# Attention output projection: `wo` divided by its row maxima before the high/low split, the row scale moved onto the attention operand, and the narrow term made conditional on a flag

A Trainium2 kernel in raw Bass, reviewed for correctness before it was run.

## The reference

~~~python
import numpy as np
import jax
import jax.numpy as jnp
def _softmax(x, axis=-1):
    return jax.nn.softmax(x, axis=axis)
def _gelu(x):
    return jax.nn.gelu(x, approximate=True)
def _silu(x):
    return jax.nn.silu(x)
def _sigmoid(x):
    return jax.nn.sigmoid(x)
def _layernorm(x, axis=-1, eps=1e-05):
    m = jnp.mean(x, axis=axis, keepdims=True)
    v = jnp.var(x, axis=axis, keepdims=True)
    return (x - m) / jnp.sqrt(v + eps)
def _scatter_add(tgt, idx, src, axis=0):
    return tgt.at[idx].add(src)
def _segment_sum(src, seg, n):
    return jax.ops.segment_sum(src, seg, n)
kernel_name = 'mk_seq_preln_d1_jaxref_r4_7fe4c6'
def setup_inputs(seed: int=0):
    np.random.seed(seed)
    _w = jnp.asarray
    def _L0_attn_setup():
        import jax, jax.numpy as jnp
        import numpy as np
        D_MODEL, N_HEADS, D_FF = (256, 16, 1024)
        SCALE = 0.1
        NUM_BITS = 8
        LEVELS = 1 << NUM_BITS
        HALF = LEVELS // 2
        MAX_EXP = 4
        EPS = 1e-05
        def pow2_weight(key, shape, max_exp=MAX_EXP):
            k1, k2 = jax.random.split(key)
            sign = jax.random.randint(k1, shape, -1, 2).astype(jnp.float32)
            e = jax.random.randint(k2, shape, max_exp, max_exp + 4).astype(jnp.float32)
            return sign * jnp.exp2(-e)
        def _layernorm(x, g, b):
            mu = jnp.mean(x, axis=-1, keepdims=True)
            var = jnp.var(x, axis=-1, keepdims=True)
            return (x - mu) * jax.lax.rsqrt(var + EPS) * g + b
        def _lookup_act(x):
            grid = (jnp.arange(LEVELS, dtype=jnp.float32) - HALF) * SCALE
            table = jax.nn.gelu(grid)
            idx = jnp.clip(jnp.round(x / SCALE).astype(jnp.int32) + HALF, 0, LEVELS - 1)
            return table[idx]
        def _linear_attention(x, wq, wk, wv, wo):
            B, S, D = x.shape
            H, Dh = (N_HEADS, D // N_HEADS)
            q = (x @ wq).reshape(B, S, H, Dh)
            k = (x @ wk).reshape(B, S, H, Dh)
            v = (x @ wv).reshape(B, S, H, Dh)
            phi_q = jax.nn.elu(q) + 1.0
            phi_k = jax.nn.elu(k) + 1.0
            kv = jnp.einsum('bshd,bshe->bhde', phi_k, v)
            z = jnp.sum(phi_k, axis=1)
            num = jnp.einsum('bshd,bhde->bshe', phi_q, kv)
            den = jnp.einsum('bshd,bhd->bsh', phi_q, z)[..., None] + 1e-06
            out = (num / den).reshape(B, S, D)
            return out @ wo
        key = jax.random.key(seed)
        ks = jax.random.split(key, 8)
        x = jax.random.normal(ks[0], (4, 512, D_MODEL), dtype=jnp.float32)
        return {'x': x, 'ln1_g': jnp.ones((D_MODEL,), jnp.float32), 'ln1_b': jnp.zeros((D_MODEL,), jnp.float32), 'wq': pow2_weight(ks[1], (D_MODEL, D_MODEL)), 'wk': pow2_weight(ks[2], (D_MODEL, D_MODEL)), 'wv': pow2_weight(ks[3], (D_MODEL, D_MODEL)), 'wo': pow2_weight(ks[4], (D_MODEL, D_MODEL)), 'ln2_g': jnp.ones((D_MODEL,), jnp.float32), 'ln2_b': jnp.zeros((D_MODEL,), jnp.float32), 'w1': pow2_weight(ks[5], (D_MODEL, D_FF)), 'w2': pow2_weight(ks[6], (D_FF, D_MODEL))}
    _L0_attn_in = _L0_attn_setup()
    def _L0_ffn_setup():
        import jax, jax.numpy as jnp
        import numpy as np
        B, S, K, N = (8, 2048, 256, 256)
        key = jax.random.key(seed)
        k1, k2, k3, k4 = jax.random.split(key, 4)
        x = jax.random.normal(k1, (B, S, K), dtype=jnp.float32)
        CB = jnp.clip(jnp.round(jax.random.normal(k2, (N, K), dtype=jnp.float32) * 42.0), -127.0, 127.0)
        SCB = jax.random.uniform(k3, (N,), dtype=jnp.float32, minval=0.5, maxval=2.0)
        bias = jax.random.normal(k4, (N,), dtype=jnp.float32) * 0.02
        return {'x': x, 'CB': CB, 'SCB': SCB, 'bias': bias}
    _L0_ffn_in = _L0_ffn_setup()
    _d = {'L0_attn_x': _L0_attn_in['x'], 'L0_attn_ln1_g': _L0_attn_in['ln1_g'], 'L0_attn_ln1_b': _L0_attn_in['ln1_b'], 'L0_attn_wq': _L0_attn_in['wq'], 'L0_attn_wk': _L0_attn_in['wk'], 'L0_attn_wv': _L0_attn_in['wv'], 'L0_attn_wo': _L0_attn_in['wo'], 'L0_attn_ln2_g': _L0_attn_in['ln2_g'], 'L0_attn_ln2_b': _L0_attn_in['ln2_b'], 'L0_attn_w1': _L0_attn_in['w1'], 'L0_attn_w2': _L0_attn_in['w2'], 'L0_ffn_CB': _L0_ffn_in['CB'], 'L0_ffn_SCB': _L0_ffn_in['SCB'], 'L0_ffn_bias': _L0_ffn_in['bias']}
    _x0 = _d['L0_attn_x']
    _d['L0_attn_x'] = jax.random.normal(jax.random.fold_in(jax.random.key(seed), 1), (2, 4096, 256), dtype=_x0.dtype)
    del _x0
    return _d
def reference(L0_attn_x, L0_attn_ln1_g, L0_attn_ln1_b, L0_attn_wq, L0_attn_wk, L0_attn_wv, L0_attn_wo, L0_attn_ln2_g, L0_attn_ln2_b, L0_attn_w1, L0_attn_w2, L0_ffn_CB, L0_ffn_SCB, L0_ffn_bias):
    def _L0_attn_ref(x, ln1_g, ln1_b, wq, wk, wv, wo, ln2_g, ln2_b, w1, w2):
        import jax, jax.numpy as jnp
        import numpy as np
        D_MODEL, N_HEADS, D_FF = (256, 16, 1024)
        SCALE = 0.1
        NUM_BITS = 8
        LEVELS = 1 << NUM_BITS
        HALF = LEVELS // 2
        MAX_EXP = 4
        EPS = 1e-05
        def pow2_weight(key, shape, max_exp=MAX_EXP):
            k1, k2 = jax.random.split(key)
            sign = jax.random.randint(k1, shape, -1, 2).astype(jnp.float32)
            e = jax.random.randint(k2, shape, max_exp, max_exp + 4).astype(jnp.float32)
            return sign * jnp.exp2(-e)
        def _layernorm(x, g, b):
            mu = jnp.mean(x, axis=-1, keepdims=True)
            var = jnp.var(x, axis=-1, keepdims=True)
            return (x - mu) * jax.lax.rsqrt(var + EPS) * g + b
        def _lookup_act(x):
            grid = (jnp.arange(LEVELS, dtype=jnp.float32) - HALF) * SCALE
            table = jax.nn.gelu(grid)
            idx = jnp.clip(jnp.round(x / SCALE).astype(jnp.int32) + HALF, 0, LEVELS - 1)
            return table[idx]
        def _linear_attention(x, wq, wk, wv, wo):
            B, S, D = x.shape
            H, Dh = (N_HEADS, D // N_HEADS)
            q = (x @ wq).reshape(B, S, H, Dh)
            k = (x @ wk).reshape(B, S, H, Dh)
            v = (x @ wv).reshape(B, S, H, Dh)
            phi_q = jax.nn.elu(q) + 1.0
            phi_k = jax.nn.elu(k) + 1.0
            kv = jnp.einsum('bshd,bshe->bhde', phi_k, v)
            z = jnp.sum(phi_k, axis=1)
            num = jnp.einsum('bshd,bhde->bshe', phi_q, kv)
            den = jnp.einsum('bshd,bhd->bsh', phi_q, z)[..., None] + 1e-06
            out = (num / den).reshape(B, S, D)
            return out @ wo
        x = x + _linear_attention(_layernorm(x, ln1_g, ln1_b), wq, wk, wv, wo)
        h = _layernorm(x, ln2_g, ln2_b)
        x = x + _lookup_act(h @ w1) @ w2
        return x
    def _L0_ffn_ref(x, CB, SCB, bias):
        import jax, jax.numpy as jnp
        import numpy as np
        B, S, K, N = (8, 2048, 256, 256)
        out = jnp.einsum('bsk,nk->bsn', x, CB)
        out = out * (SCB * (1.0 / 127.0)) + bias
        return out
    x = L0_attn_x
    x = x + _L0_attn_ref(_layernorm(x, axis=-1), L0_attn_ln1_g, L0_attn_ln1_b, L0_attn_wq, L0_attn_wk, L0_attn_wv, L0_attn_wo, L0_attn_ln2_g, L0_attn_ln2_b, L0_attn_w1, L0_attn_w2)
    x = x + _L0_ffn_ref(_layernorm(x, axis=-1), L0_ffn_CB, L0_ffn_SCB, L0_ffn_bias)
    return x
_drawn_inputs = setup_inputs
def setup_inputs(seed=0):
    import zlib
    import numpy as np
    out = dict(_drawn_inputs(seed))
    spreads = {'L0_attn_ln1_g': (1.0, 0.6),
     'L0_attn_ln1_b': (0.0, 0.626),
     'L0_attn_ln2_g': (1.0, 0.585),
     'L0_attn_ln2_b': (0.0, 0.471)}
    factors = {'L0_attn_wq': 8.0,
     'L0_attn_wk': 8.0,
     'L0_attn_wv': 4.83,
     'L0_attn_wo': 4.556,
     'L0_ffn_bias': 25.329}
    for name, (base, spread) in spreads.items():
        noise = np.random.default_rng([zlib.crc32(name.encode()), seed]).standard_normal(out[name].shape)
        drawn = base * np.exp(spread * noise) if base else spread * noise
        out[name] = jnp.asarray(drawn.astype(out[name].dtype))
    for name, factor in factors.items():
        out[name] = (out[name] * factor).astype(out[name].dtype)
    return out
~~~

## The kernel before

This version passed the check below.

Parts that the change does not touch are left out, as marked.

~~~python
from contextlib import ExitStack
import concourse.bass as bass
from concourse import mybir
F32 = mybir.dt.float32
F32R = mybir.dt.float32r
I8 = mybir.dt.int8
I32 = mybir.dt.int32
ALU = mybir.AluOpType
ACT = mybir.ActivationFunctionType
AX = mybir.AxisListType
P = 128
D = 256
KT = D // P
FF = 1024
MT = FF // P
HEAD = 16
GH = P // HEAD
CHUNK = 512
TT = CHUNK // P
EPS = 1e-5
STEP = 0.1
KVW = P + 1
NDW = P + GH
SLOTS = 4
# ... lines 25 to 30 left out
def build(nc, x, ln1_g, ln1_b, wq, wk, wv, wo, ln2_g, ln2_b, w1, w2, cb, scb, bias, out):
    B, S, _ = x.shape
    CHUNKS = B * S // CHUNK
    PER_SEQ = S // CHUNK
    PAIRS = CHUNKS // 2
    x_v = x.rearrange("b s d -> (b s) d").rearrange("(c p j) d -> c p (j d)", p=P, j=TT)
    out_v = out.rearrange("b s d -> (b s) d").rearrange("(c p j) d -> c p (j d)", p=P, j=TT)
    CE = TT * D
    W1_AT, W2_AT, CB_AT = 0, KT * FF, KT * FF + MT * D
    W2ND = CB_AT + KT * D
    SLICES = PAIRS - 2
    SLICE = W2ND // SLICES
    ctx = ExitStack()
    with ctx:
        def sb(name, shape, dt=F32):
            return ctx.enter_context(nc.sbuf_tensor(name, shape, dt))
        def sem(name):
            return ctx.enter_context(nc.semaphore(name))
        def carve(arena):
            at = [0]
            def take(n):
                at[0] += n
                return arena[:, at[0] - n:at[0]]
            return take
        phi = sb("phi_q", [P, CHUNKS * CE])
        w_hi = sb("w_hi", [P, W2ND], F32R)
        w_lo = sb("w_lo", [P, W2ND], F32R)
        wo_hi = sb("wo_hi", [P, KT * D], F32R)
        wo_lo = sb("wo_lo", [P, KT * D], F32R)
        stats_all = sb("ln0_scale_shift", [P, CHUNKS * 2 * TT])
        kv = sb("kv_blocks", [P, B * KT * NDW])
        phi_now = sb("phi_q_now", [P, CE])
        ident = sb("ident", [P, P])
        mask = sb("head_mask", [P, P])
        mask8 = sb("head_mask_by_head", [P, GH])
        lnp = sb("ln_gains_biases", [P, 4 * KT])
        minus_half = sb("minus_half", [P, 2 * TT])
        flag_cols = sb("flag_cols", [P, 2 + SLICES + 2])
        flags = sb("flags", [1, 2])
        bn = sb("bn_stats", [P, TT * 6])
        bn_b = sb("bn_stats_b", [P, TT * 6])
        mv1 = [sb(f"mean_var_1{p}", [P, TT * 2]) for p in range(2)]
        mv2 = sb("mean_var_2", [P, TT * 2])
        mv3 = sb("mean_var_3", [P, TT * 2])
        u1 = [sb(f"pow_arg_1{p}", [P, 2 * TT]) for p in range(2)]
        sc1 = [sb(f"scale_shift_1{p}", [P, 4 * TT]) for p in range(2)]
        u2, u3, r2, r3 = (sb(n, [P, TT]) for n in ("pow_arg_2", "pow_arg_3", "rstd_2", "rstd_3"))
# ... lines 78 to 115 left out
        psum = ctx.enter_context(nc.psum_tensor("psum", [P, 8, CHUNK], F32))
        def bank(b):
            return psum[:, b, :]
        TP, QB, PP, KV = 0, 2, 4, 6
        AB, BB, SA, SB2 = 0, 2, 4, 6
        def is_chunk(c, n):
            return isinstance(c, int) and c == n
        def of_chunk(c, usual, first):
            return first if is_chunk(c, 0) else usual
        def within(c):
            return not isinstance(c, int) or c < CHUNKS
        names = """held_pool held_vector kv_zeroed ident_made masks_made half_made cb_turned cb_copied wq_hi_done wkv_hi_done wo_hi_done wq_lo_done
            wkv_lo_done tables_ready w2_half xb_half xp_half bn_half mv_half u_half pow_half n_half turned_half s_hi_half s_lo_half cb_half ot_half out_half
            wo_lo_done flag_col flag_max flag_turned flag1 flag2 w_hi_done w_lo_done w_flag ones_made
            bn1 mv1_ready u1_ready pow1 shift1 shift1_kept n1_ready n1_turned a1_ready hi1 lo1 kv_tile q_ready
            kv_tile_read q_exp phi_q_ready exp_k phi_k_done kv_done kv_ready
            stats_now y_ready phi_copied num_tile den_plus den_inv attn_tile attn_turned s_hi_a s_lo_a
            o_done y2_ready bn2 mv2_ready u2_ready pow2 n2_ready n2_turned h_bias_turned h_bias_ready h_hi_ready h_lo_ready
            w1_tile grid_ready t_ready t_hi_ready t_lo_v t_lo_p w2_tile xz_ready xp_ready bn3 mv3_ready u3_ready
            pow3 n3_ready n3_turned s_hi_c s_lo_c cb_done ot_ready xb_ready out_ready scb_scaled""".split()
        s = {n: sem(n) for n in names}
        loaded = {n: sem("loaded_" + n) for n in "wq wk wv wo cb w1 w2 ln scb bias".split()}
        x2_loaded = [sem(f"loaded_x2_{p}") for p in range(2)]
        x1_loaded = [sem(f"loaded_x1_{p}") for p in range(2)]
        stored = sem("stored")
        def fm(a):
            return a.rearrange("p (k n) -> p k n", k=KT)
        def tm(a):
# ... lines 144 to 154 left out
        def _(sp):
            sp.sem_inc(stored, 16)
            sp.dma_start(x1[0], x_v[0]).then_inc(x1_loaded[0], 16)
            sp.dma_start(fm(wq_raw), wq.rearrange("(k p) n -> p k n", p=P)).then_inc(loaded["wq"], 16)
            sp.dma_start(x1[1], x_v[1]).then_inc(x1_loaded[1], 16)
            sp.dma_start(fm(cb_raw), cb.rearrange("(k p) n -> p k n", p=P)).then_inc(loaded["cb"], 16)
            sp.dma_start(fm(wo_raw), wo.rearrange("(k p) n -> p k n", p=P)).then_inc(loaded["wo"], 16)
            sp.dma_start(w_raw[:, W1_AT:W2_AT].rearrange("p (k n) -> p k n", k=KT),
                         w1.rearrange("(k p) n -> p k n", p=P)).then_inc(loaded["w1"], 16)
            sp.dma_start(w_raw[:, W2_AT:CB_AT].rearrange("p (k n) -> p k n", k=MT),
                         w2.rearrange("(k p) n -> p k n", p=P)).then_inc(loaded["w2"], 16)
# ... lines 166 to 198 left out
        def _(g):
            nc.gpsimd.memset(ident[:, :], 0.0).then_inc(s["ident_made"], 1)
            nc.gpsimd.memset(minus_half[:, :], -0.5).then_inc(s["half_made"], 1)
            g.wait_ge(s["ident_made"], 1)
            nc.gpsimd.affine_select(out=ident[:, :], in_=ident[:, :], compare_op=ALU.not_equal, fill=1.0, base=0,
                                    pattern=[[-1, P]], channel_multiplier=1).then_inc(s["ident_made"], 1)
            def power1(c, p):
# ... lines 206 to 208 left out
                nc.gpsimd.tensor_scalar(u1[p][:, 0:TT], var, 1.0, EPS, ALU.mult, ALU.add)
                nc.gpsimd.tensor_scalar(u1[p][:, TT:2 * TT], var, 1.0 + EPS, EPS * EPS, ALU.mult, ALU.add).then_inc(s["u1_ready"], 1)
                g.wait_ge(s["u1_ready"], c + 1)
                if p == 0 and isinstance(c, int) and c == 0:
                    g.wait_ge(s["half_made"], 1)
                nc.gpsimd.tensor_tensor(sc1[p][:, 0:2 * TT], u1[p][:, :], minus_half[:, :], ALU.pow).then_inc(s["pow1"], 1)
            def low1(c, p):
                wait(g, s["hi1"], c + 1)
                wait(g, s["q_ready"], c)
                nc.gpsimd.tensor_tensor(n_lo[p], a1, n_hi[p].bitcast(F32), ALU.subtract).then_inc(s["lo1"], 1)
            g.sem_inc(s["out_ready"], 1)
            g.sem_inc(s["xb_ready"], 2)
            power1(0, 0)
            g.wait_ge(s["wkv_hi_done"], 1)
            nc.gpsimd.tensor_tensor(wkv_lo, wkv_raw, wkv_hi.bitcast(F32), ALU.subtract).then_inc(s["wkv_lo_done"], 1)
            power1(1, 1)
            nc.gpsimd.memset(mask[:, :], 1.0)
            nc.gpsimd.memset(mask8[:, :], 1.0).then_inc(s["masks_made"], 1)
            for n, sign in enumerate((1, -1)):
                g.wait_ge(s["masks_made"], n + 1)
                base = 0 if sign == 1 else HEAD - 1
                nc.gpsimd.affine_select(out=mask[:, :], in_=mask[:, :], compare_op=ALU.is_ge, fill=0.0, base=base,
                                        pattern=[[-sign * HEAD, GH], [0, HEAD]], channel_multiplier=sign)
                nc.gpsimd.affine_select(out=mask8[:, :], in_=mask8[:, :], compare_op=ALU.is_ge, fill=0.0, base=base,
                                        pattern=[[-sign * HEAD, GH]], channel_multiplier=sign).then_inc(s["masks_made"], 1)
            g.wait_ge(s["wo_hi_done"], 1)
            nc.gpsimd.tensor_tensor(wo_lo[:, :], wo_raw, wo_hi[:, :].bitcast(F32), ALU.subtract).then_inc(s["wo_lo_done"], 1)
            def power(c, u, r, mv, ready, arg, done):
                wait(g, s[ready], c + 1)
                hold(g, s["held_pool"])
                nc.gpsimd.tensor_scalar(u[:, :], mv[:, 1:2 * TT:2], 1.0, EPS, ALU.mult, ALU.add).then_inc(s[arg], 1)
                g.wait_ge(s[arg], c + 1)
                nc.gpsimd.tensor_tensor(r[:, :], u[:, :], minus_half[:, 0:TT], ALU.pow).then_inc(s[done], 1)
            def first_norm(c, p, turn):
                wait(g, s["y_ready"], c)
                hold(g, s["held_pool"])
                nc.gpsimd.tensor_copy(st2[:, :], chunk(stats_all, c, 2 * TT)).then_inc(s["stats_now"], 1)
                g.wait_ge(s["stats_now"], c + 1)
                g.wait_ge(x2_loaded[p], turn * 16 + 16)
# ... lines 248 to 253 left out
            def mlp_low(c, m):
                n = c * (MT // 2) + m // 2
                wait(g, s["t_hi_ready"], c * MT + (m + 1))
                nc.gpsimd.tensor_tensor(t_lo[m % SLOTS], tf[m % 2], t_hi[m % SLOTS].bitcast(F32), ALU.subtract).then_inc(s["t_lo_p"], 1)
            def body(i, p, turn, prv, main, nxt, nn):
                if main:
                    wait(g, s["xp_ready"], i)
                    g.wait_ge(s["y2_ready"], i + 1)
                    nc.gpsimd.tensor_tensor(xz, x2[p], y2, ALU.add).then_inc(s["xz_ready"], 1)
                    mlp_low(i, 0)
                if prv:
# ... lines 265 to 275 left out
                if prv:
                    wait(g, stored, i * 16)
                    nc.gpsimd.tensor_tensor(tm(xb), tm(xp), bias_b.unsqueeze(1).to_broadcast([P, TT, D]),
                                            ALU.add).then_inc(s["xb_ready"], 1)
                if prv:
                    g.wait_ge(s["ot_ready"], i + 2)
                    g.wait_ge(s["xb_ready"], i + 2)
                    nc.gpsimd.tensor_tensor(xb, ot, xb, ALU.add).then_inc(s["out_ready"], 1)
            def pair(it):
                for p in range(2):
# ... lines 286 to 288 left out
                    if within(c + 3):
                        power1(c + 3, 1 - p)
                    if is_chunk(c, CHUNKS - 3):
                        g.wait_ge(s["w_hi_done"], SLICES)
                        g.wait_ge(s["w_lo_done"], SLICES)
                        first_norm(0, 0, 0)
                    if is_chunk(c, CHUNKS - 2):
                        power(0, u2, r2, mv2, "mv2_ready", "u2_ready", "pow2")
            power1(2, 0)
            with g.Fori(0, PAIRS - 2) as it:
                pair(it)
            pair(PAIRS - 2)
            pair(PAIRS - 1)
            first_norm(1, 1, 0)
            g.wait_ge(loaded["scb"], 16)
            nc.gpsimd.tensor_scalar(scb_b, scb_b, 1.0 / 127.0, 0.0, ALU.mult, ALU.add).then_inc(s["scb_scaled"], 1)
            g.wait_ge(loaded["bias"], 16)
            body(0, 0, 0, False, True, True, True)
            body(1, 1, 0, True, True, True, True)
# ... lines 308 to 312 left out
            for h in range(2):
                g.wait_ge(s["mv_half"], h + 1)
                nc.gpsimd.tensor_scalar(u3[:, 2 * h:2 * h + 2], mv3[:, 4 * h + 1:4 * h + 4:2], 1.0, EPS, ALU.mult, ALU.add).then_inc(s["u_half"], 1)
                g.wait_ge(s["u_half"], h + 1)
                nc.gpsimd.tensor_tensor(r3[:, 2 * h:2 * h + 2], u3[:, 2 * h:2 * h + 2], minus_half[:, 0:2], ALU.pow).then_inc(s["pow_half"], 1)
            g.wait_ge(stored, CHUNKS * 16)
            for h in range(2):
                nc.gpsimd.tensor_tensor(half_tm(xb, h).rearrange("p (j d) -> p j d", j=TT // 2),
                                        half_tm(xp, h).rearrange("p (j d) -> p j d", j=TT // 2),
                                        bias_b.unsqueeze(1).to_broadcast([P, TT // 2, D]), ALU.add).then_inc(s["xb_half"], 1)
        @block.scalar
        def _(a):
            act = nc.scalar.activation
            a.dma_start(wkv_raw.rearrange("p (k n) -> p k n", k=KT)[:, :, 0:D], wk.rearrange("(k p) n -> p k n", p=P)).then_inc(loaded["wk"], 16)
            a.dma_start(wkv_raw.rearrange("p (k n) -> p k n", k=KT)[:, :, D:2 * D], wv.rearrange("(k p) n -> p k n", p=P)).then_inc(loaded["wv"], 16)
            with nc.allow_non_contiguous_dma(reason="256 gains and biases, once"):
                for n, v in enumerate((ln1_g, ln1_b, ln2_g, ln2_b)):
                    a.dma_start(lnp[:, n * KT:(n + 1) * KT], v.rearrange("(k p) -> p k", p=P)).then_inc(loaded["ln"], 16)
            a.sem_inc(s["kv_tile_read"], 2)
            a.sem_inc(s["grid_ready"], 2)
            a.sem_inc(s["q_exp"], 1)
            a.wait_ge(s["tables_ready"], 1)
            act(table_out[:, :], table_in[:, :], ACT.Exp)
            a.wait_ge(loaded["wq"], 16)
            act(wq_hi, wq_raw, ACT.Copy).then_inc(s["wq_hi_done"], 1)
            a.wait_ge(loaded["wk"], 16)
            a.wait_ge(loaded["wv"], 16)
            act(wkv_hi, wkv_raw, ACT.Copy).then_inc(s["wkv_hi_done"], 1)
            a.wait_ge(loaded["wo"], 16)
            act(wo_hi[:, :], wo_raw, ACT.Copy).then_inc(s["wo_hi_done"], 1)
            a.wait_ge(loaded["ln"], 4 * 16)
            def gain(c, ready, src_bank, dst, row, done):
                wait(a, s[ready], c + 1)
                for k in range(KT):
                    i = act(fm(dst)[:, k], bank(src_bank + k), ACT.Identity,
                            scale=lnp[:, 2 * row * KT + k:2 * row * KT + k + 1],
                            bias=lnp[:, (2 * row + 1) * KT + k:(2 * row + 1) * KT + k + 1])
                i.then_inc(s[done], 1)
            def gain1(c):
                wait(a, s["hi1"], c)
# ... lines 353 to 355 left out
            a.wait_ge(s["cb_turned"], 1)
            act(w_raw[:, CB_AT:W2ND], bank(PP), ACT.Copy).then_inc(s["cb_copied"], 1)
            a.wait_ge(loaded["w1"], 16)
            a.wait_ge(loaded["w2"], 16)
            a.wait_ge(s["h_bias_turned"], 1)
            act(h_bias[:, :], bank(PP + 1)[:, 0:MT], ACT.Copy, scale=1.0 / STEP).then_inc(s["h_bias_ready"], 1)
            a.wait_ge(s["cb_copied"], 1)
            def k_tile(c, j):
# ... lines 364 to 367 left out
                act(e_k[j % 2], pb[:, 0:D], ACT.Exp)
                act(relu_k[j % 2], pb[:, 0:D], ACT.Relu).then_inc(s["exp_k"], 1)
                a.wait_ge(s["kv_done"], t + 1)
                act(v_one[j].rearrange("p (k n) -> p k n", k=KT)[:, :, 0:P],
                    pb[:, D:2 * D].rearrange("p (k n) -> p k n", k=KT), ACT.Copy).then_inc(s["kv_tile_read"], 1)
            def q_chunk(c):
                a.wait_ge(s["q_ready"], c + 2)
                wait(a, s["phi_q_ready"], c + 1)
                act(e_q, psum[:, QB:QB + KT, :].rearrange("p k n -> p (k n)"), ACT.Exp)
                act(relu_q, psum[:, QB:QB + KT, :].rearrange("p k n -> p (k n)"), ACT.Relu).then_inc(s["q_exp"], 1)
            def copy_phi(c):
                wait(a, s["num_tile"], c * TT)
                act(phi_now[:, :], chunk(phi, c), ACT.Copy).then_inc(s["phi_copied"], 1)
            def high(c, turned, b, done):
                b = of_chunk(c, b, AB)
                dst = s0_hi if done == "s_hi_a" and is_chunk(c, 0) else s_hi
                a.wait_ge(s[turned], c + 1)
                for k in range(KT):
                    act(fm(dst)[:, k], bank(b + k), ACT.Copy).then_inc(s[done], 1)
            def high_h(c):
                b = of_chunk(c, SB2, AB)
                a.wait_ge(s["n2_turned"], c + 1)
                wait(a, s["w1_tile"], c * MT)
                for k in range(KT):
                    act(fm(h_hi)[:, k], bank(b + k), ACT.Copy,
                        scale=lnp[:, 2 * KT + k:2 * KT + k + 1]).then_inc(s["h_hi_ready"], 1)
            def pair(it):
                if splits(it):
                    act(w_hi[:, bass.ds(it * SLICE, SLICE)], w_raw[:, bass.ds(it * SLICE, SLICE)], ACT.Copy).then_inc(s["w_hi_done"], 1)
                for p in range(2):
                    c = it * 2 + p
# ... lines 399 to 412 left out
                    q_chunk(c)
            a.wait_ge(s["ones_made"], 1)
            with a.Fori(0, PAIRS - 2) as it:
                pair(it)
# ... lines 417 to 470 left out
        def _(v):
# ... lines 472 to 515 left out
            def phi_key(c, j):
# ... lines 517 to 519 left out
                ve.scalar_tensor_tensor(out=phi_k[j], in0=e_k[j % 2], scalar=1.0, in1=relu_k[j % 2],
                                        op0=ALU.min, op1=ALU.add).then_inc(s["phi_k_done"], 1)
            def phi_query(c):
                v.wait_ge(s["q_exp"], c + 2)
                ve.scalar_tensor_tensor(out=chunk(phi, c), in0=e_q, scalar=1.0, in1=relu_q,
                                        op0=ALU.min, op1=ALU.add).then_inc(s["phi_q_ready"], 1)
            def flag_column(first, n, col):
                ve.tensor_reduce(flag_cols[:, col:col + 1], flag_cols[:, first:first + n], AX.X, ALU.max).then_inc(s["flag_max"], 1)
            def flag_value(b, turns, done):
                v.wait_ge(s["flag_turned"], turns)
                ve.tensor_reduce(flags[0:1, turns - 1:turns], psum[0:1, b, 0:P], AX.X, ALU.max).then_inc(s[done], 1)
            stats1(0, 0, 0)
            v.wait_ge(s["wq_hi_done"], 1)
            ve.tensor_tensor(wq_lo, wq_raw, wq_hi.bitcast(F32), ALU.subtract).then_inc(s["wq_lo_done"], 1)
            v.wait_ge(s["wq_lo_done"], 1)
            ve.tensor_reduce(flag_cols[:, 0:1], wq_lo.bitcast(F32), AX.X, ALU.max, apply_absolute_value=True)
            norm1(0, 0)
            stats1(1, 1, 0)
            v.wait_ge(s["wkv_lo_done"], 1)
            ve.tensor_reduce(flag_cols[:, 1:2], fm(wkv_lo.bitcast(F32))[:, :, 0:D], AX.XY, ALU.max,
                             apply_absolute_value=True).then_inc(s["flag_col"], 1)
            v.wait_ge(s["flag_col"], 1)
            flag_column(0, 2, 2 + SLICES)
            high1(0, 0)
            flag_value(QB, 1, "flag1")
            v.wait_ge(s["hi1"], 1)
            ve.tensor_tensor(n_lo[0], a1, n_hi[0].bitcast(F32), ALU.subtract).then_inc(s["lo1"], 1)
            norm1(1, 1)
            stats1(2, 0, 1)
            def finalize(seq):
                v.wait_ge(s["kv_done"], SLOTS + (seq + 1) * PER_SEQ * TT)
                src = bank(KV + seq)[:, 0:KT * KVW].rearrange("p (k n) -> p k n", k=KT)
                blocks = kv[:, seq * KT * NDW:(seq + 1) * KT * NDW].rearrange("p (k n) -> p k n", k=KT)
                ve.tensor_tensor(blocks[:, :, 0:P], src[:, :, 0:P], mask[:, :].unsqueeze(1).to_broadcast([P, KT, P]), ALU.mult)
                for k in range(KT):
                    i = ve.tensor_scalar(blocks[:, k, P:NDW], mask8[:, :], src[:, k, P:KVW], None, ALU.mult)
                i.then_inc(s["kv_ready"], 1)
            def attend(c, half):
                n = c * 2 + half
# ... lines 559 to 562 left out
                ve.tensor_scalar(den[:, :].rearrange("p (b k h) -> p b k h", b=2, k=KT), dens, 1e-6, None,
                                 ALU.add).then_inc(s["den_plus"], 1)
                v.wait_ge(s["den_plus"], n + 1)
                ve.reciprocal(rden[:, :], den[:, :]).then_inc(s["den_inv"], 1)
                v.wait_ge(s["den_inv"], n + 1)
                wait(v, s["attn_turned"], c)
                for r in range(2):
                    ve.tensor_tensor(tm(at_)[:, 2 * half + r].rearrange("p (k h e) -> p k h e", k=KT, h=GH),
                                     src[r][:, :, 0:P].rearrange("p k (h e) -> p k h e", h=GH),
                                     rden[:, r * 2 * GH:(r + 1) * 2 * GH].rearrange("p (k h) -> p k h", k=KT)
                                     .unsqueeze(3).to_broadcast([P, KT, GH, HEAD]),
                                     ALU.mult).then_inc(s["attn_tile"], 1)
            def normalise(c, src, mv, r, powered, done):
                v.wait_ge(s[powered], c + 1)
                for j in range(TT):
                    i = ve.tensor_scalar(tm(nt)[:, j], tm(src)[:, j], mv[:, 2 * j:2 * j + 1], r[:, j:j + 1],
                                         ALU.subtract, ALU.mult)
                i.then_inc(s[done], 1)
            def two(b):
                return psum[:, b:b + 2, :].rearrange("p k n -> p (k n)")
            def mlp_low(c, m):
                v.wait_ge(s["t_hi_ready"], c * MT + (m + 1))
                ve.tensor_tensor(t_lo[m % SLOTS], tf[m % 2], t_hi[m % SLOTS].bitcast(F32), ALU.subtract).then_inc(s["t_lo_v"], 1)
            def low(c, b, ready, done):
                hi_, lo_ = (s0_hi, s0_lo) if done == "s_lo_a" and is_chunk(c, 0) else (s_hi, s_lo)
                for k in range(KT):
                    v.wait_ge(s[ready], c * KT + (k + 1))
                    ve.tensor_tensor(fm(lo_)[:, k], bank(b + k), fm(hi_)[:, k].bitcast(F32), ALU.subtract).then_inc(s[done], 1)
            def attn_low(c):
                low(c, of_chunk(c, SB2, AB), "s_hi_a", "s_lo_a")
            def first_residual(c):
                v.wait_ge(s["o_done"], c + 1)
                v.wait_ge(s["y_ready"], c + 1)
                wait(v, s["xz_ready"], c)
                ve.tensor_tensor(y2, two(of_chunk(c, SB2, AB)), yb, ALU.add).then_inc(s["y2_ready"], 1)
                v.wait_ge(s["y2_ready"], c + 1)
                stats(c, y2, bn, mv2, "bn2", "mv2_ready")
# ... lines 600 to 602 left out
            def low_h(c):
                b = of_chunk(c, SB2, AB)
                for k in range(KT):
                    v.wait_ge(s["h_hi_ready"], c * KT + (k + 1))
                    ve.scalar_tensor_tensor(out=fm(h_lo)[:, k], in0=bank(b + k), scalar=lnp[:, 2 * KT + k:2 * KT + k + 1],
                                            in1=fm(h_hi)[:, k].bitcast(F32), op0=ALU.mult,
                                            op1=ALU.subtract).then_inc(s["h_lo_ready"], 1)
            def body(i, prv, main, nxt, nn):
                if prv:
# ... lines 612 to 614 left out
                    v.wait_ge(s["xb_ready"], i + 1)
                    ve.tensor_tensor(xp, two(BB), xz, ALU.add).then_inc(s["xp_ready"], 1)
                    v.wait_ge(s["xp_ready"], c + 1)
                    sums(xp, bn_b, "bn3")
# ... lines 619 to 650 left out
            def pair(it):
                for p in range(2):
# ... lines 653 to 675 left out
                    if p == 1 and splits(it):
                        v.wait_ge(s["w_lo_done"], it + 1)
                        ve.tensor_reduce(flag_cols[:, bass.ds(it + 2, 1)], w_lo[:, bass.ds(it * SLICE, SLICE)].bitcast(F32),
                                         AX.X, ALU.max, apply_absolute_value=True).then_inc(s["w_flag"], 1)
                    if is_chunk(c, CHUNKS - 3):
                        attn_low(0)
# ... lines 682 to 689 left out
                    if not is_chunk(c, CHUNKS - 4):
                        phi_query(c)
            after_seq0 = PER_SEQ // 2 + 1
            with v.Fori(0, after_seq0) as it:
                pair(it)
            v.wait_ge(s["masks_made"], 3)
            finalize(0)
            with v.Fori(after_seq0, PAIRS - 2) as it:
                pair(it)
            v.wait_ge(s["w_flag"], SLICES)
            flag_column(2, SLICES, 3 + SLICES)
            pair(PAIRS - 2)
            pair(PAIRS - 1)
            body(0, False, True, True, True)
            v.wait_ge(s["scb_scaled"], 1)
            with v.Fori(1, CHUNKS - 2) as i:
                body(i, True, True, True, True)
            body(CHUNKS - 2, True, True, True, False)
            body(CHUNKS - 1, True, True, False, False)
            v.wait_ge(s["xz_ready"], CHUNKS)
            v.wait_ge(s["xb_ready"], CHUNKS + 1)
            for h in range(2):
                v.wait_ge(s["w2_half"], h + 1)
                ve.tensor_tensor(half_tm(xp, h), bank(BB + h), half_tm(xz, h), ALU.add).then_inc(s["xp_half"], 1)
                v.wait_ge(s["xp_half"], h + 1)
                for j in (2 * h, 2 * h + 1):
# ... lines 716 to 727 left out
            for h in range(2):
                v.wait_ge(s["s_hi_half"], h + 1)
                ve.tensor_tensor(half_fm(s_lo, h), bank(SA + h).rearrange("p (k n) -> p k n", k=KT),
                                 half_fm(s_hi, h).bitcast(F32), ALU.subtract).then_inc(s["s_lo_half"], 1)
            v.wait_ge(s["out_ready"], CHUNKS)
            for h in range(2):
# ... lines 734 to 741 left out
        def _(pe):
# ... lines 743 to 782 left out
            def phase1(exact):
# ... lines 784 to 820 left out
                def pair(it, seq):
                    for p in range(2):
# ... lines 823 to 831 left out
                        if is_chunk(c, CHUNKS - 4):
                            pe.wait_ge(s["a1_ready"], c + 2)
                            pe.wait_ge(s["kv_ready"], 1)
                            attention(0, 0, 0)
                        if is_chunk(c, CHUNKS - 3):
                            pe.wait_ge(s["a1_ready"], c + 2)
                            turn_attention(0)
                        if is_chunk(c, CHUNKS - 2):
                            pe.wait_ge(s["a1_ready"], c + 2)
                            pe.wait_ge(s["wo_lo_done"], 1)
                            attention_out(0)
                        if is_chunk(c, CHUNKS - 1):
                            turn2(0)
                        query(c, p)
                        if is_chunk(c, CHUNKS - 1):
                            pe.wait_ge(s["kv_tile_read"], CHUNKS * TT + 2)
                            attention(1, 0, 0)
                        gather(c, seq, 2)
                        gather(c, seq, 3)
                        if is_chunk(c, CHUNKS - 4):
                            attention(0, 0, 1)
                            pe.wait_ge(s["flag_max"], 2)
                            turn_flag(3 + SLICES, KV)
                        if is_chunk(c, CHUNKS - 1):
                            attention(1, 0, 1)
                for seq in range(B):
                    first, end = seq * PER_SEQ // 2, (seq + 1) * PER_SEQ // 2
                    with pe.Fori(first, end - 2 if seq == B - 1 else end) as it:
                        pair(it, seq)
                pair(PAIRS - 2, B - 1)
                pair(PAIRS - 1, B - 1)
            def attention(c, seq, half):
# ... lines 864 to 875 left out
            def turn_attention(c):
# ... lines 877 to 880 left out
                turn(at_, of_chunk(c, SB2, AB), "attn_turned")
            def rows(b, hi, lo, wh, wl, narrow):
                for j in range(TT):
                    terms = []
                    for k in range(KT):
                        h, l = fm(hi)[:, k, j * P:(j + 1) * P], fm(lo)[:, k, j * P:(j + 1) * P]
                        terms += [(h, wh[:, k]), (l, wh[:, k])]
                        if narrow:
                            terms.append((h, wl[:, k]))
                    i = products(bank(b + j // 2)[:, (j % 2) * D:(j % 2 + 1) * D], terms, True)
                return i
            def attention_out(c):
                pe.wait_ge(s["s_hi_a"], c * KT + KT)
                pe.wait_ge(s["s_lo_a"], c * KT + KT)
                rows(of_chunk(c, SB2, AB), of_chunk(c, s_hi, s0_hi), of_chunk(c, s_lo, s0_lo), woh, wol, True).then_inc(s["o_done"], 1)
            def turn2(c):
                pe.wait_ge(s["n2_ready"], c + 1)
                pe.wait_ge(s["y2_ready"], c + 1)
                turn(nt, of_chunk(c, SB2, AB), "n2_turned")
            def phase2(exact):
                def weight_terms(hi, lo, wh, wl):
                    terms = [(hi, wh), (lo, wh)]
                    return terms if exact else terms + [(hi, wl)]
                def up(c, m):
# ... lines 905 to 910 left out
                    for k in range(KT):
                        h, l = fm(h_hi)[:, k], fm(h_lo)[:, k]
                        terms += [(w1h[:, k, cols], h), (w1h[:, k, cols], l)]
                        if not exact:
                            terms.append((w1l[:, k, cols], h))
                    products(bank(AB + m % 2), terms, True).then_inc(s["w1_tile"], 1)
                def down(c, m):
                    if m == 0:
                        wait(pe, s["xp_ready"], c)
                    pe.wait_ge(s["t_hi_ready"], c * MT + (m + 1))
                    pe.wait_ge(s["t_lo_p" if m % 2 == 0 else "t_lo_v"], c * (MT // 2) + (m // 2 + 1))
                    for j in range(TT):
                        h, l = (t[m % SLOTS][:, j * P:(j + 1) * P] for t in (t_hi, t_lo))
# ... lines 924 to 929 left out
                def body(i, prv, main, nxt, attend_seq, attended):
                    if main:
                        up(i, 0)
                        up(i, 1)
                    if nxt:
                        turn_attention(i + 1)
                    if main:
                        up(i, 2)
                        up(i, 3)
                        down(i, 0)
                    if nxt:
                        attention_out(i + 1)
                    if main:
                        down(i, 1)
                        up(i, 4)
                    if prv:
                        pe.wait_ge(s["n3_ready"], i)
                        pe.wait_ge(s["attn_tile"], attended)
                        turn(nt, SA, "n3_turned")
                    if main:
                        down(i, 2)
# ... lines 951 to 953 left out
                    if prv:
                        pe.wait_ge(s["s_hi_c"], i * KT)
                        pe.wait_ge(s["s_lo_c"], i * KT)
                        rows(SA, s_hi, s_lo, cbh, cbl, not exact).then_inc(s["cb_done"], 1)
                    if nxt and prv:
                        turn2(i + 1)
# ... lines 960 to 999 left out
                            terms += weight_terms(hi, lo, cbh[:, k], cbl[:, k])
                        i = products(bank(AB + h)[:, r * D:(r + 1) * D], terms, True)
                    i.then_inc(s["cb_half"], 1)
            pe.wait_ge(s["kv_zeroed"], 1)
            for b in range(B):
                mm(bank(KV + b)[:, 0:KT * KVW], zeros[:, 0:P], zeros[:, 0:KT * KVW], start=True)
            def turn_flag(col, b):
                nc.tensor.transpose(bank(b)[0:1, 0:P], flag_cols[:, col:col + 1], ident[:, :]).then_inc(s["flag_turned"], 1)
            pe.wait_ge(s["flag_max"], 1)
            turn_flag(2 + SLICES, QB)
            def project_bias():
                pe.wait_ge(loaded["ln"], 4 * 16)
                pe.wait_ge(loaded["w1"], 16)
                w1 = w_raw[:, W1_AT:W2_AT].rearrange("p (k n) -> p k n", k=KT)
                for m in range(MT):
                    i = products(bank(PP + 1)[:, m:m + 1],
                                 [(w1[:, k, m * P:(m + 1) * P], lnp[:, 3 * KT + k:3 * KT + k + 1]) for k in range(KT)], True)
                i.then_inc(s["h_bias_turned"], 1)
            project_bias()
            pe.wait_ge(s["h_bias_ready"], 1)
            pe.wait_ge(s["cb_copied"], 1)
            pe.wait_ge(s["flag1"], 1)
            largest = pe.value_load(flags[0:1, 0:1].bitcast(I32))
            with pe.If(largest == 0):
                phase1(exact=True)
            with pe.Else():
                phase1(exact=False)
            pe.wait_ge(s["flag2"], 1)
            pe.wait_ge(s["w_lo_done"], SLICES)
            largest = pe.value_load(flags[0:1, 1:2].bitcast(I32))
            with pe.If(largest == 0):
                phase2(exact=True)
            with pe.Else():
                phase2(exact=False)
_INS = ['L0_attn_x', 'L0_attn_ln1_g', 'L0_attn_ln1_b', 'L0_attn_wq', 'L0_attn_wk', 'L0_attn_wv', 'L0_attn_wo',
        'L0_attn_ln2_g', 'L0_attn_ln2_b', 'L0_attn_w1', 'L0_attn_w2', 'L0_ffn_CB', 'L0_ffn_SCB', 'L0_ffn_bias']
def kernel(**inputs):
    import numpy as _np
    import concourse.bacc as _bacc
    from concourse import mybir as _mybir
    from concourse.bass_utils import run_bass_kernel_spmd as _run
    nc = _bacc.Bacc("TRN2", target_bir_lowering=False, num_devices=1)
    arrays, args = {}, []
    for name in _INS:
        a = _np.ascontiguousarray(inputs[name])
        arrays[f"in_{name}_dram"] = a
        args.append(nc.dram_tensor(f"in_{name}_dram", a.shape, _mybir.dt.from_np(a.dtype), kind="ExternalInput").ap())
    shape = inputs['L0_attn_x'].shape
    args.append(nc.dram_tensor("out_0_dram", shape, _mybir.dt.float32, kind="ExternalOutput").ap())
    build(nc, *args)
    r = _run(nc, [arrays], core_ids=[0])
    return r.results[0]["out_0_dram"]
~~~

## The change

Each row of `wo` is divided by its largest magnitude. Weights that are a common factor times powers of two then become exact in float32r, and their low part is zero. The row scale is applied instead to the transposed attention when its high and low parts are formed. The low part of `wo` joins the existing `flag2` test, so phase 2 drops the third product of the output projection whenever every low part is zero. The extra 2 KiB per partition for `wo_rest` is paid for by a smaller DMA scratch.

~~~diff
--- before.py
+++ after.py
@@ -56,17 +56,19 @@
         w_hi = sb("w_hi", [P, W2ND], F32R)
         w_lo = sb("w_lo", [P, W2ND], F32R)
         wo_hi = sb("wo_hi", [P, KT * D], F32R)
         wo_lo = sb("wo_lo", [P, KT * D], F32R)
+        wo_rest = sb("wo_rest", [P, KT * D])
+        wo_scale, wo_inv = sb("wo_row_scale", [P, KT]), sb("wo_row_scale_inverse", [P, KT])
         stats_all = sb("ln0_scale_shift", [P, CHUNKS * 2 * TT])
         kv = sb("kv_blocks", [P, B * KT * NDW])
         phi_now = sb("phi_q_now", [P, CE])
         ident = sb("ident", [P, P])
         mask = sb("head_mask", [P, P])
         mask8 = sb("head_mask_by_head", [P, GH])
         lnp = sb("ln_gains_biases", [P, 4 * KT])
         minus_half = sb("minus_half", [P, 2 * TT])
-        flag_cols = sb("flag_cols", [P, 2 + SLICES + 2])
+        flag_cols = sb("flag_cols", [P, 2 + SLICES + 3])
         flags = sb("flags", [1, 2])
         bn = sb("bn_stats", [P, TT * 6])
         bn_b = sb("bn_stats_b", [P, TT * 6])
         mv1 = [sb(f"mean_var_1{p}", [P, TT * 2]) for p in range(2)]
@@ -125,9 +127,9 @@
         def within(c):
             return not isinstance(c, int) or c < CHUNKS
         names = """held_pool held_vector kv_zeroed ident_made masks_made half_made cb_turned cb_copied wq_hi_done wkv_hi_done wo_hi_done wq_lo_done
             wkv_lo_done tables_ready w2_half xb_half xp_half bn_half mv_half u_half pow_half n_half turned_half s_hi_half s_lo_half cb_half ot_half out_half
-            wo_lo_done flag_col flag_max flag_turned flag1 flag2 w_hi_done w_lo_done w_flag ones_made
+            wo_max wo_scaled wo_inverse wo_parted wo_left wo_lo_done flag_col flag_max flag_turned flag1 flag2 w_hi_done w_lo_done w_flag ones_made
             bn1 mv1_ready u1_ready pow1 shift1 shift1_kept n1_ready n1_turned a1_ready hi1 lo1 kv_tile q_ready
             kv_tile_read q_exp phi_q_ready exp_k phi_k_done kv_done kv_ready
             stats_now y_ready phi_copied num_tile den_plus den_inv attn_tile attn_turned s_hi_a s_lo_a
             o_done y2_ready bn2 mv2_ready u2_ready pow2 n2_ready n2_turned h_bias_turned h_bias_ready h_hi_ready h_lo_ready
@@ -230,10 +232,23 @@
                 nc.gpsimd.affine_select(out=mask[:, :], in_=mask[:, :], compare_op=ALU.is_ge, fill=0.0, base=base,
                                         pattern=[[-sign * HEAD, GH], [0, HEAD]], channel_multiplier=sign)
                 nc.gpsimd.affine_select(out=mask8[:, :], in_=mask8[:, :], compare_op=ALU.is_ge, fill=0.0, base=base,
                                         pattern=[[-sign * HEAD, GH]], channel_multiplier=sign).then_inc(s["masks_made"], 1)
-            g.wait_ge(s["wo_hi_done"], 1)
-            nc.gpsimd.tensor_tensor(wo_lo[:, :], wo_raw, wo_hi[:, :].bitcast(F32), ALU.subtract).then_inc(s["wo_lo_done"], 1)
+            def split_wo():
+                g.wait_ge(s["wo_inverse"], 1)
+                for k in range(KT):
+                    nc.gpsimd.tensor_scalar(fm(wo_hi[:, :])[:, k], fm(wo_raw)[:, k], wo_inv[:, k:k + 1], 0.0, ALU.mult,
+                                            ALU.add).then_inc(s["wo_hi_done"], 1)
+                g.wait_ge(s["wo_hi_done"], KT)
+                for k in range(KT):
+                    nc.gpsimd.tensor_scalar(fm(wo_rest[:, :])[:, k], fm(wo_hi[:, :])[:, k].bitcast(F32), wo_scale[:, k:k + 1], 0.0,
+                                            ALU.mult, ALU.add).then_inc(s["wo_parted"], 1)
+                g.wait_ge(s["wo_parted"], KT)
+                nc.gpsimd.tensor_tensor(wo_rest[:, :], wo_raw, wo_rest[:, :], ALU.subtract).then_inc(s["wo_left"], 1)
+                g.wait_ge(s["wo_left"], 1)
+                for k in range(KT):
+                    nc.gpsimd.tensor_scalar(fm(wo_lo[:, :])[:, k], fm(wo_rest[:, :])[:, k], wo_inv[:, k:k + 1], 0.0, ALU.mult,
+                                            ALU.add).then_inc(s["wo_lo_done"], 1)
             def power(c, u, r, mv, ready, arg, done):
                 wait(g, s[ready], c + 1)
                 hold(g, s["held_pool"])
                 nc.gpsimd.tensor_scalar(u[:, :], mv[:, 1:2 * TT:2], 1.0, EPS, ALU.mult, ALU.add).then_inc(s[arg], 1)
@@ -294,8 +309,9 @@
                         first_norm(0, 0, 0)
                     if is_chunk(c, CHUNKS - 2):
                         power(0, u2, r2, mv2, "mv2_ready", "u2_ready", "pow2")
             power1(2, 0)
+            split_wo()
             with g.Fori(0, PAIRS - 2) as it:
                 pair(it)
             pair(PAIRS - 2)
             pair(PAIRS - 1)
@@ -337,10 +353,8 @@
             act(wq_hi, wq_raw, ACT.Copy).then_inc(s["wq_hi_done"], 1)
             a.wait_ge(loaded["wk"], 16)
             a.wait_ge(loaded["wv"], 16)
             act(wkv_hi, wkv_raw, ACT.Copy).then_inc(s["wkv_hi_done"], 1)
-            a.wait_ge(loaded["wo"], 16)
-            act(wo_hi[:, :], wo_raw, ACT.Copy).then_inc(s["wo_hi_done"], 1)
             a.wait_ge(loaded["ln"], 4 * 16)
             def gain(c, ready, src_bank, dst, row, done):
                 wait(a, s[ready], c + 1)
                 for k in range(KT):
@@ -382,9 +396,10 @@
                 b = of_chunk(c, b, AB)
                 dst = s0_hi if done == "s_hi_a" and is_chunk(c, 0) else s_hi
                 a.wait_ge(s[turned], c + 1)
                 for k in range(KT):
-                    act(fm(dst)[:, k], bank(b + k), ACT.Copy).then_inc(s[done], 1)
+                    act(fm(dst)[:, k], bank(b + k), ACT.Copy,
+                        scale=wo_scale[:, k:k + 1] if done == "s_hi_a" else 1.0).then_inc(s[done], 1)
             def high_h(c):
                 b = of_chunk(c, SB2, AB)
                 a.wait_ge(s["n2_turned"], c + 1)
                 wait(a, s["w1_tile"], c * MT)
@@ -538,15 +553,23 @@
             v.wait_ge(s["wkv_lo_done"], 1)
             ve.tensor_reduce(flag_cols[:, 1:2], fm(wkv_lo.bitcast(F32))[:, :, 0:D], AX.XY, ALU.max,
                              apply_absolute_value=True).then_inc(s["flag_col"], 1)
             v.wait_ge(s["flag_col"], 1)
-            flag_column(0, 2, 2 + SLICES)
+            flag_column(0, 2, 3 + SLICES)
             high1(0, 0)
             flag_value(QB, 1, "flag1")
             v.wait_ge(s["hi1"], 1)
             ve.tensor_tensor(n_lo[0], a1, n_hi[0].bitcast(F32), ALU.subtract).then_inc(s["lo1"], 1)
             norm1(1, 1)
             stats1(2, 0, 1)
+            v.wait_ge(loaded["wo"], 16)
+            for k in range(KT):
+                i = ve.tensor_reduce(wo_scale[:, k:k + 1], fm(wo_raw)[:, k], AX.X, ALU.max, apply_absolute_value=True)
+            i.then_inc(s["wo_max"], 1)
+            v.wait_ge(s["wo_max"], 1)
+            ve.tensor_scalar(wo_scale[:, :], wo_scale[:, :], 1e-30, None, ALU.max).then_inc(s["wo_scaled"], 1)
+            v.wait_ge(s["wo_scaled"], 1)
+            ve.reciprocal(wo_inv[:, :], wo_scale[:, :]).then_inc(s["wo_inverse"], 1)
             def finalize(seq):
                 v.wait_ge(s["kv_done"], SLOTS + (seq + 1) * PER_SEQ * TT)
                 src = bank(KV + seq)[:, 0:KT * KVW].rearrange("p (k n) -> p k n", k=KT)
                 blocks = kv[:, seq * KT * NDW:(seq + 1) * KT * NDW].rearrange("p (k n) -> p k n", k=KT)
@@ -586,9 +609,14 @@
             def low(c, b, ready, done):
                 hi_, lo_ = (s0_hi, s0_lo) if done == "s_lo_a" and is_chunk(c, 0) else (s_hi, s_lo)
                 for k in range(KT):
                     v.wait_ge(s[ready], c * KT + (k + 1))
-                    ve.tensor_tensor(fm(lo_)[:, k], bank(b + k), fm(hi_)[:, k].bitcast(F32), ALU.subtract).then_inc(s[done], 1)
+                    if done == "s_lo_a":
+                        ve.scalar_tensor_tensor(out=fm(lo_)[:, k], in0=bank(b + k), scalar=wo_scale[:, k:k + 1],
+                                                in1=fm(hi_)[:, k].bitcast(F32), op0=ALU.mult,
+                                                op1=ALU.subtract).then_inc(s[done], 1)
+                    else:
+                        ve.tensor_tensor(fm(lo_)[:, k], bank(b + k), fm(hi_)[:, k].bitcast(F32), ALU.subtract).then_inc(s[done], 1)
             def attn_low(c):
                 low(c, of_chunk(c, SB2, AB), "s_hi_a", "s_lo_a")
             def first_residual(c):
                 v.wait_ge(s["o_done"], c + 1)
@@ -695,10 +723,13 @@
             v.wait_ge(s["masks_made"], 3)
             finalize(0)
             with v.Fori(after_seq0, PAIRS - 2) as it:
                 pair(it)
-            v.wait_ge(s["w_flag"], SLICES)
-            flag_column(2, SLICES, 3 + SLICES)
+            v.wait_ge(s["wo_lo_done"], KT)
+            ve.tensor_reduce(flag_cols[:, 2 + SLICES:3 + SLICES], wo_lo[:, :].bitcast(F32), AX.X, ALU.max,
+                             apply_absolute_value=True).then_inc(s["w_flag"], 1)
+            v.wait_ge(s["w_flag"], SLICES + 1)
+            flag_column(2, SLICES + 1, 4 + SLICES)
             pair(PAIRS - 2)
             pair(PAIRS - 1)
             body(0, False, True, True, True)
             v.wait_ge(s["scb_scaled"], 1)
@@ -837,10 +868,10 @@
                             pe.wait_ge(s["a1_ready"], c + 2)
                             turn_attention(0)
                         if is_chunk(c, CHUNKS - 2):
                             pe.wait_ge(s["a1_ready"], c + 2)
-                            pe.wait_ge(s["wo_lo_done"], 1)
-                            attention_out(0)
+                            pe.wait_ge(s["wo_lo_done"], KT)
+                            attention_out(0, True)
                         if is_chunk(c, CHUNKS - 1):
                             turn2(0)
                         query(c, p)
                         if is_chunk(c, CHUNKS - 1):
@@ -850,9 +881,9 @@
                         gather(c, seq, 3)
                         if is_chunk(c, CHUNKS - 4):
                             attention(0, 0, 1)
                             pe.wait_ge(s["flag_max"], 2)
-                            turn_flag(3 + SLICES, KV)
+                            turn_flag(4 + SLICES, KV)
                         if is_chunk(c, CHUNKS - 1):
                             attention(1, 0, 1)
                 for seq in range(B):
                     first, end = seq * PER_SEQ // 2, (seq + 1) * PER_SEQ // 2
@@ -888,12 +919,12 @@
                         if narrow:
                             terms.append((h, wl[:, k]))
                     i = products(bank(b + j // 2)[:, (j % 2) * D:(j % 2 + 1) * D], terms, True)
                 return i
-            def attention_out(c):
+            def attention_out(c, narrow):
                 pe.wait_ge(s["s_hi_a"], c * KT + KT)
                 pe.wait_ge(s["s_lo_a"], c * KT + KT)
-                rows(of_chunk(c, SB2, AB), of_chunk(c, s_hi, s0_hi), of_chunk(c, s_lo, s0_lo), woh, wol, True).then_inc(s["o_done"], 1)
+                rows(of_chunk(c, SB2, AB), of_chunk(c, s_hi, s0_hi), of_chunk(c, s_lo, s0_lo), woh, wol, narrow).then_inc(s["o_done"], 1)
             def turn2(c):
                 pe.wait_ge(s["n2_ready"], c + 1)
                 pe.wait_ge(s["y2_ready"], c + 1)
                 turn(nt, of_chunk(c, SB2, AB), "n2_turned")
@@ -937,9 +968,9 @@
                         up(i, 2)
                         up(i, 3)
                         down(i, 0)
                     if nxt:
-                        attention_out(i + 1)
+                        attention_out(i + 1, not exact)
                     if main:
                         down(i, 1)
                         up(i, 4)
                     if prv:
@@ -1005,9 +1036,9 @@
                 mm(bank(KV + b)[:, 0:KT * KVW], zeros[:, 0:P], zeros[:, 0:KT * KVW], start=True)
             def turn_flag(col, b):
                 nc.tensor.transpose(bank(b)[0:1, 0:P], flag_cols[:, col:col + 1], ident[:, :]).then_inc(s["flag_turned"], 1)
             pe.wait_ge(s["flag_max"], 1)
-            turn_flag(2 + SLICES, QB)
+            turn_flag(3 + SLICES, QB)
             def project_bias():
                 pe.wait_ge(loaded["ln"], 4 * 16)
                 pe.wait_ge(loaded["w1"], 16)
                 w1 = w_raw[:, W1_AT:W2_AT].rearrange("p (k n) -> p k n", k=KT)
@@ -1037,9 +1068,9 @@
     import numpy as _np
     import concourse.bacc as _bacc
     from concourse import mybir as _mybir
     from concourse.bass_utils import run_bass_kernel_spmd as _run
-    nc = _bacc.Bacc("TRN2", target_bir_lowering=False, num_devices=1)
+    nc = _bacc.Bacc("TRN2", target_bir_lowering=False, num_devices=1, dynamic_dma_scratch_size=1024)
     arrays, args = {}, []
     for name in _INS:
         a = _np.ascontiguousarray(inputs[name])
         arrays[f"in_{name}_dram"] = a
~~~

## The check

The check is the build for the chip, then a run in the instruction-level simulator with its race detector on. The run must end, and the outputs must be finite and agree with the reference within bounds. The ways it can end:

A. it passes
B. a data race: two accesses to the same memory (SBUF, PSUM or DRAM) that nothing orders, a PSUM bank conflict among them
C. a semaphore race: a wait that different increments can meet, or an increment or clear that is not ordered with a wait and can change what the wait sees
D. deadlock or hang: instructions wait on each other for ever, whether the build finds the cycle, the simulator stops, or the run times out
E. NaN or inf turns up in an output or on the way
F. wrong values: finite, but they differ from the reference by more than the check allows
G. a read of memory that was never written or still holds another tile's data, or an access out of bounds
H. the build refuses the kernel: no space, an operand or instruction that the hardware rules do not allow, or a check of the builder such as low-precision accumulation
I. the chip stops the program with an error

## The review, before the run

**New chain, engine by engine.** DVE waits `loaded["wo"]` at 16. It then writes both columns of `wo_scale` with two reductions, and the second one increments `wo_max`. The in-place max waits `wo_max` at 1, and the reciprocal waits `wo_scaled` at 1. The Trainium skill ("VectorE: DVE Perf Modes") says a same-engine read after write needs a semaphore, and each step here has one. Letting only the last of two DVE writes signal follows the existing `flag_cols[:, 0:1]` / `flag_col` pattern.

Pool enters `split_wo` after `wo_inverse`, which also covers `wo_scale` and the load of `wo_raw`. Its counts are `wo_hi_done` 2 of KT=2, `wo_parted` 2 of 2, `wo_left` 1 of 1 and `wo_lo_done` 2. PE and DVE both wait for KT on the last. Each of these semaphores is now incremented by one engine only.

**Deadlock.** Pool's `split_wo` follows `power1(2, 0)`, which needs `stats1(2, 0, 1)`. DVE issues that before its `wo` block. After it, DVE waits only on the load and on itself until `wo_inverse`. SP issues the `wo` load fifth, with no wait shown before it. DVE's later wait on `wo_lo_done` sits after loop trips that follow `split_wo` on Pool. No cycle appears.

**Readers of `wo_scale`.** ACT's `high` waits `attn_turned`, which comes from PE. That transpose consumes DVE's `at_`, written long after `wo_scaled`. DVE's `low` is on the writing engine, which has itself waited for `wo_scaled` by then. `wo_scale` is not written again.

**Flag columns.** SLICES = 6, so the tensor has 11 columns.
- Columns 0–1 hold the phase-1 flags, 2–7 the slices, 8 the new `wo_lo` flag, 9 the phase-1 maximum and 10 the phase-2 maximum.
- `flag_column(0, 2, 3 + SLICES)` writes 9 and `turn_flag(3 + SLICES, QB)` reads 9.
- `flag_column(2, SLICES + 1, 4 + SLICES)` reduces 2–8 into 10, and `turn_flag(4 + SLICES, KV)` reads 10.
- `w_flag` totals 7 and is awaited at 7. `flag_max` still totals 2.

**Layout.** `wo` is loaded as `"(k p) n -> p k n"`, so `wo_scale[:, k]` belongs to feature k·128+p. `bank(b + k)` in `high` and `low` has the same features on partitions. Both parts use the same scale, and only for `s_hi_a` / `s_lo_a`. The `cb` path keeps 1.0.

**Numerics.** `wo` is ±2^-e·f with f = fp32(4.556), or zero. The quotient lies within about one fp32 ulp of a power of two. Rounding to float32r gives that power, so `wo_rest` and `wo_lo` become zero. If the rounding behaved otherwise, the low part would be nonzero, the flag would be set, and the third term would be kept. Chunk 0 always keeps it through `attention_out(0, True)`. A zero row gets scale 1e-30 and yields zeros, not inf.

**Operand forms.** Copy with a per-partition scale is already used in `high_h`, and `scalar_tensor_tensor` from PSUM is already used in `low_h`. Pool already writes float32r. A pointer scalar on Pool's `tensor_scalar` next to an immediate is not in the visible old code, but it is an ordinary form.

**Space.** The additions are 2048 + 16 + 4 bytes per partition. The scratch setting drops to 1024; with the skill's SBUF figure of 16 KiB as the old size, that frees 15 KiB. All visible DMAs are issued from SP or ACT, which do not use the Pool descriptor ring. Five more semaphores make about 122.

**Least trusted place.** The position of `wo_raw` is in omitted lines, and its last Pool read moved from before `power1(2, 0)` to after it. An overlay written with only `pow1` ≥ 3 behind it would now race. Visible phase-1 writers of early chunks never waited on the old split's `wo_lo_done` either. Phase-2 buffers are written after DVE's wait on `wo_lo_done`, or after many Pool handshakes. The reduced scratch is the second doubt.

Chances: A 0.78, B 0.06, C 0.01, D 0.03, E 0.01, F 0.04, G 0.01, H 0.05, I 0.01.

Forecast: A

## The result

The version passed the check. It also gave the right result on a Trainium2 chip.

## Which parts matter

Each of these was run through the same check:

- the change without its part at lines 341 to 542 (from `a.wait_ge(loaded["wo"], 16)`) of the kernel before: produced NaN or inf ("NonfiniteError: psum has 128 nan elements, 100%")
- the change without its part at lines 549 to 700 (from `def finalize(seq):`) of the kernel before: deadlocked ("DeadlockException: Deadlock detected! / simulate(): machine quiescent with 12 timeline(s) still parked — deadlock: /   core 0 I-1321: parked on SemWait { wait: SyncWait { sync_type: semaphore, id: 159, ant_name: Some("exp_k"), wait_mode: sem_ge_reg, wait_value: None, wait_reg: Some("DVE_tmp_1318") }, receive_overhead_ns: 11 }")

## Why

**Flag columns.** With SLICES = 6, `flag_cols` has 11 columns. DVE's `flag_column(0, 2, 3 + SLICES)` writes column 9. PE reads that column with `turn_flag(3 + SLICES, QB)` after `pe.wait_ge(s["flag_max"], 1)`.

The run without the part at lines 341 to 542 keeps the old `flag_column(0, 2, 2 + SLICES)`, which writes column 8, while PE still transposes column 9. Nothing writes that column, so it holds NaN. The transpose output `bank(b)[0:1, 0:P]` has 128 elements, which matches "psum has 128 nan elements, 100%". Writer and reader have to move together, and in the full change they do.

The second maximum is consistent by the same count. The `wo_lo` flag goes to column 8, `flag_column(2, SLICES + 1, 4 + SLICES)` reduces columns 2 to 8 into column 10, and `turn_flag(4 + SLICES, KV)` reads column 10. `v.wait_ge(s["w_flag"], SLICES + 1)` asks for 7, which is six slices plus one. Waiting for only SLICES would not have covered the new reduction. Not run.

**The scale chain.** In code order, Pool runs `power1(2, 0)`, then `split_wo()`, then its loop. `split_wo` begins with `g.wait_ge(s["wo_inverse"], 1)`. The only increment is DVE's `ve.reciprocal(wo_inv[:, :], wo_scale[:, :])`, placed after `stats1(2, 0, 1)` and before DVE's loops.

The run without the part at lines 549 to 700 drops that reciprocal, so Pool can never reach its loop. The printed parked wait is on `exp_k` with a DVE register. `exp_k` is incremented by ACT in `k_tile`. The links from there back to Pool's missing loop work run partly through code that is not printed, so that path is inferred; that Pool cannot pass `wo_inverse` follows from the code.

In the full version DVE computes the inverse before any wait that depends on Pool's later work, and Pool's split precedes DVE's `v.wait_ge(s["wo_lo_done"], KT)`. There is no cycle. Inside the DVE chain `wo_max`, `wo_scaled` and `wo_inverse` separate each write from the next read.

**Counts on the split.** Pool raises `wo_hi_done`, `wo_parted` and `wo_lo_done` once per k, so KT = 2 each. `pe.wait_ge(s["wo_lo_done"], KT)` covers both halves. Left at 1, that wait would not itself cover the second half of `wo_lo`. PE would then rest on the longer path through DVE, which waits for KT before the maximum that raises `flag_max` to 2; PE waits for that 2 in chunk CHUNKS - 4, before `attention_out(0, True)`. Not run.

**Values.** Column k of `wo_scale` belongs to features k·128+p, the same features that lie on the partitions of `bank(b + k)`. ACT's `high` and DVE's `low` multiply by the same column, and only for `s_hi_a` and `s_lo_a`. The product with the divided weights is therefore unchanged, rounding aside. Scaling only the high part would make the low part restore the unscaled attention. Scaling only the low part would still add up to the scaled attention, but with a low part that is no longer small. Each reduced run contains one of these cases but fails on its other fault first, so neither was tested.

A nonzero `wo` entry is, up to its sign, a power of two times one fp32 factor. If float32r rounding yields the exact power, `wo_hi * wo_scale` equals `wo_raw` and the low part is zero. If any low part is left nonzero, the value behind `flag2` is nonzero and `attention_out(i + 1, not exact)` keeps the third product.

**Not settled.** No run shows which branch of `flag2` was taken. The reduced runs failed on the faults above, so they show nothing about the scaled split, the `wo_lo` flag, or the ACT copy into `wo_hi` that the first one retained. The smaller `dynamic_dma_scratch_size` was not varied. The layout of `wo_raw` is not printed; the race detector reported nothing on the full version.

## On a chip

A simulator pass leaves open whether the chip's reciprocal and float32r rounding make every element of `wo_lo` exactly zero. By the code this bears on which `flag2` branch runs; a nonzero low part keeps the third product. The chip run gave the right result, but nothing shown says which branch it took.

## The review in hindsight

The forecast was right. The deciding steps were the column count, where "writes 9 and `turn_flag(3 + SLICES, QB)` reads 9" was worked out with SLICES = 6, and the tracing of `wo_inverse` from DVE to Pool. The two reduced runs fail where those two links are cut: one transposes a column that was never written, the other leaves Pool without its only increment.

The place named as least trusted, an overlay on `wo_raw`, raised no report from the race detector. It was a fair doubt because the placement is in lines that are not printed.

One step was stated more firmly than its support. "Rounding to float32r gives that power" rests on a width of float32r that no printed line or page states. The next sentence of the review covered the other case through the flag, so the forecast did not depend on it.

## What to carry to other kernels

When a change inserts a column into a shared scratch tensor, renumber every writer and reader and count them with real numbers. A single writer left at the old index can make the reader take memory that was never written, as the first reduced run showed.

When one engine's prologue gains a wait, find every increment it needs and check that the incrementing engine reaches them before any wait that depends, directly or through other engines, on the first engine's later work. Removing the increment stopped the whole machine, and the printed parked wait was on a different semaphore from the missing one.
